# Regrouping of the edge list (122 groups, first-layer start at group 32), with spline-argument batching for a group count that is not a multiple of five, and retuned near-part pacing

A Trainium2 kernel in Tile, reviewed for correctness before it was run.

## The reference

~~~python
import numpy as np
import jax
import jax.numpy as jnp
def _softmax(x, axis=-1):
    return jax.nn.softmax(x, axis=axis)
def _gelu(x):
    return jax.nn.gelu(x, approximate=True)
def _silu(x):
    return jax.nn.silu(x)
def _sigmoid(x):
    return jax.nn.sigmoid(x)
def _layernorm(x, axis=-1, eps=1e-05):
    m = jnp.mean(x, axis=axis, keepdims=True)
    v = jnp.var(x, axis=axis, keepdims=True)
    return (x - m) / jnp.sqrt(v + eps)
def _scatter_add(tgt, idx, src, axis=0):
    return tgt.at[idx].add(src)
def _segment_sum(src, seg, n):
    return jax.ops.segment_sum(src, seg, n)
kernel_name = 'mk_gnn_resnorm_d2_gnn_r8_890f8f'
def setup_inputs(seed: int=0):
    np.random.seed(seed)
    _w = jnp.asarray
    def _rec_inputs():
        import jax
        import jax.numpy as jnp
        _gk = jax.random.key(seed)
        x = -0.0005121 + 1.001 * jax.random.normal(jax.random.fold_in(_gk, 1), (12500, 32), jnp.float32)
        src = jax.random.randint(jax.random.fold_in(_gk, 2), (400000,), 0, 12500, jnp.int32)
        dst = jax.random.randint(jax.random.fold_in(_gk, 3), (400000,), 0, 12500, jnp.int32)
        _o = jnp.argsort(dst, stable=True)
        src = src[_o]
        dst = dst[_o]
        edge_attr_2 = jax.random.uniform(jax.random.fold_in(_gk, 12), (400000, 2), jnp.float32, 0.0, 1)
        edge_type_8 = jax.random.randint(jax.random.fold_in(_gk, 14), (400000,), 0, 8, jnp.int32)
        return (x, src, dst, edge_attr_2, edge_type_8)
    x, src, dst, edge_attr_2, edge_type_8 = _rec_inputs()
    def _L0_gnn_setup():
        import jax, jax.numpy as jnp
        import numpy as np
        N_NODES = 12500
        N_EDGES = 400000
        IN_CH = 32
        OUT_CH = 32
        DIM = 2
        KSIZE = 3
        def _basis(pseudo):
            p = jnp.clip(pseudo, 0.0, 1.0)
            grid = jnp.linspace(0.0, 1.0, KSIZE, dtype=p.dtype)
            dist = jnp.abs(p[:, :, None] - grid[None, None, :])
            b = jnp.maximum(1.0 - dist * (KSIZE - 1), 0.0)
            basis = jnp.einsum('ea,eb->eab', b[:, 0], b[:, 1])
            return basis.reshape(p.shape[0], -1)
        key = jax.random.key(seed)
        k1, k2, k3, k4, k5, k6 = jax.random.split(key, 6)
        x = jax.random.normal(k1, (N_NODES, IN_CH), dtype=jnp.float32)
        pseudo = jax.random.uniform(k2, (N_EDGES, DIM), dtype=jnp.float32)
        weight = jax.random.normal(k3, (KSIZE * KSIZE, IN_CH, OUT_CH), dtype=jnp.float32) / np.sqrt(IN_CH)
        root_w = jax.random.normal(k4, (OUT_CH, IN_CH), dtype=jnp.float32) / np.sqrt(IN_CH)
        root_b = jax.random.normal(k5, (OUT_CH,), dtype=jnp.float32) * 0.01
        edge_index = jax.random.randint(k6, (2, N_EDGES), 0, N_NODES, dtype=jnp.int64)
        return {'x': x, 'pseudo': pseudo, 'weight': weight, 'root_w': root_w, 'root_b': root_b, 'edge_index': edge_index}
    _L0_gnn_all = _L0_gnn_setup()
    _L0_gnn_in = {k: v for k, v in _L0_gnn_all.items() if k in ('weight', 'root_w', 'root_b')}
    del _L0_gnn_all
    def _L1_gnn_setup():
        import jax, jax.numpy as jnp
        import numpy as np
        N_NODES = 6250
        N_EDGES = 200000
        D = 32
        NUM_BASES = 4
        NUM_RELATIONS = 8
        key = jax.random.key(seed)
        k = jax.random.split(key, 6)
        x = jax.random.normal(k[0], (N_NODES, D), dtype=jnp.float32)
        W = jax.random.normal(k[1], (NUM_BASES, D, D), dtype=jnp.float32) / np.sqrt(D)
        etw = jax.random.normal(k[2], (NUM_BASES, NUM_RELATIONS), dtype=jnp.float32)
        src = jax.random.randint(k[3], (N_EDGES,), 0, N_NODES, dtype=jnp.int32)
        dst = jax.random.randint(k[4], (N_EDGES,), 0, N_NODES, dtype=jnp.int32)
        edge_type = jax.random.randint(k[5], (N_EDGES,), 0, NUM_RELATIONS, dtype=jnp.int32)
        return {'x': x, 'W': W, 'edge_type_weight': etw, 'src': src, 'dst': dst, 'edge_type': edge_type}
    _L1_gnn_all = _L1_gnn_setup()
    _L1_gnn_in = {k: v for k, v in _L1_gnn_all.items() if k in ('W', 'edge_type_weight')}
    del _L1_gnn_all
    return {'x': x, 'src': src, 'dst': dst, 'edge_attr_2': edge_attr_2, 'edge_type_8': edge_type_8, 'L0_gnn_weight': _L0_gnn_in['weight'], 'L0_gnn_root_w': _L0_gnn_in['root_w'], 'L0_gnn_root_b': _L0_gnn_in['root_b'], 'L1_gnn_W': _L1_gnn_in['W'], 'L1_gnn_edge_type_weight': _L1_gnn_in['edge_type_weight']}
def reference(x, src, dst, edge_attr_2, edge_type_8, L0_gnn_weight, L0_gnn_root_w, L0_gnn_root_b, L1_gnn_W, L1_gnn_edge_type_weight):
    import jax
    import jax.numpy as jnp
    def _L0_gnn_ref(x, pseudo, weight, root_w, root_b, edge_index):
        import jax, jax.numpy as jnp
        import numpy as np
        N_NODES = 12500
        N_EDGES = 400000
        IN_CH = 32
        OUT_CH = 32
        DIM = 2
        KSIZE = 3
        def _basis(pseudo):
            p = jnp.clip(pseudo, 0.0, 1.0)
            grid = jnp.linspace(0.0, 1.0, KSIZE, dtype=p.dtype)
            dist = jnp.abs(p[:, :, None] - grid[None, None, :])
            b = jnp.maximum(1.0 - dist * (KSIZE - 1), 0.0)
            basis = jnp.einsum('ea,eb->eab', b[:, 0], b[:, 1])
            return basis.reshape(p.shape[0], -1)
        row, col = (edge_index[0], edge_index[1])
        basis = _basis(pseudo)
        messages = jnp.einsum('ek,ei,kio->eo', basis, x[row], weight)
        out = jnp.zeros((x.shape[0], weight.shape[2]), dtype=x.dtype).at[col].add(messages)
        degree = jnp.zeros((x.shape[0],), dtype=x.dtype).at[col].add(jnp.ones_like(col, dtype=x.dtype))
        out = out / jnp.maximum(degree, 1.0)[:, None]
        out = out + x @ root_w.T + root_b
        return out
    def _L1_gnn_ref(x, W, edge_type_weight, src, dst, edge_type):
        import jax, jax.numpy as jnp
        import numpy as np
        N_NODES = 6250
        N_EDGES = 200000
        D = 32
        NUM_BASES = 4
        NUM_RELATIONS = 8
        n_nodes = x.shape[0]
        num_bases = W.shape[0]
        out = jnp.zeros((n_nodes, W.shape[2]), dtype=x.dtype)
        x_src = x[src]
        for b in range(num_bases):
            m = x_src @ W[b]
            m = m * edge_type_weight[b][edge_type][:, None]
            out = out + jax.ops.segment_sum(m, dst, num_segments=n_nodes)
        return out
    edge_index = jnp.stack([src, dst])
    x = _layernorm(x + _L0_gnn_ref(x, edge_attr_2, L0_gnn_weight, L0_gnn_root_w, L0_gnn_root_b, edge_index), axis=-1)
    x = _layernorm(x + _L1_gnn_ref(x, L1_gnn_W, L1_gnn_edge_type_weight, src, dst, edge_type_8), axis=-1)
    return x
_drawn_inputs = setup_inputs
def setup_inputs(seed=0):
    import zlib
    import numpy as np
    out = dict(_drawn_inputs(seed))
    spreads = {}
    factors = {'L0_gnn_root_b': 5.814}
    for name, (base, spread) in spreads.items():
        noise = np.random.default_rng([zlib.crc32(name.encode()), seed]).standard_normal(out[name].shape)
        drawn = base * np.exp(spread * noise) if base else spread * noise
        out[name] = jnp.asarray(drawn.astype(out[name].dtype))
    for name, factor in factors.items():
        out[name] = (out[name] * factor).astype(out[name].dtype)
    return out
~~~

## The kernel before

This version passed the check below.

Parts that the change does not touch are left out, as marked.

~~~python
from contextlib import ExitStack
import concourse.bass as bass
import concourse.tile as tile
from concourse import mybir
from concourse.bass import ds
from concourse.masks import make_identity
from concourse._compat import with_exitstack
F32 = mybir.dt.float32
BF16 = mybir.dt.bfloat16
I16 = mybir.dt.int16
I32 = mybir.dt.int32
AF = mybir.ActivationFunctionType
ALU = mybir.AluOpType
AX = mybir.AxisListType
P = 128
EPS = 1e-5
@with_exitstack
def kernel_body(
    ctx: ExitStack,
    tc: tile.TileContext,
    x: bass.AP,
    src: bass.AP,
# ... lines 23 to 31 left out
):
    nc = tc.nc
    N, D = x.shape
    E = src.shape[0]
    K, NB, NR = w0.shape[0], w1.shape[0], etw.shape[1]
    CH, NG, G0 = 18, 120, 30
    GE = P * CH
    SUB = 6
    NS = CH // SUB
    PER = P * N // E
    T1 = E // P - NG * CH
    T0 = T1 + CH * G0
    N0 = PER * T1
    W0 = K * D
    W1 = NB * D
    KR = 96
    KJ = W0 // KR
    NW = (N + P - 1) // P
    TAIL = N - (NW - 1) * P
    WB = 4
    NQ = (NW + WB - 1) // WB
    STEP = PER * CH
    MAXR = STEP + 10
    BT, JQ, NN = 56, 14, 8
    QH, RR = JQ // 2, JQ * NN
    CUTS = (0, 2, 4, 7)
    NB0, NB1 = (T0 + BT - 1) // BT, (T1 + BT - 1) // BT
    FAR = 4.5
    CO, C1 = 5, 10
    CHS = 25
    NGS = E // (P * CHS)
    M3 = 3 * D
    B = 7
    BL = 3
    NBL = NW // B
    TG = P // NBL
    NTAB = (N + P + P - 1) // P * P
    DUMMY = NTAB - P
    assert NBL * B == NW
    assert 8 * NG <= GE // 2 and 1024 <= GE and PER * E == P * N and NGS * CHS * P == E and T1 > 0 and NS * SUB == CH
    assert DUMMY >= N and NG <= P and NTAB // P % 9 == 0 and G0 % CO == 0
    assert WB * JQ == BT and MAXR % 2 == 0 and 2 * SUB * D + MAXR <= 4 * P and KJ * MAXR + 6 * CH <= 4 * P and NB0 * BT * P <= E and RR <= P
    assert WB * D == P and NTAB >= NW * P and W1 == P
    SRC_UNIT = P * NR
    assert N * SRC_UNIT < 1 << 24
    const = ctx.enter_context(tc.tile_pool(name="const", bufs=1))
    keep = ctx.enter_context(tc.tile_pool(name="keep", bufs=1))
    dram = ctx.enter_context(tc.tile_pool(name="dram", bufs=1, space=bass.MemoryType.DRAM))
    work = ctx.enter_context(tc.tile_pool(name="work", bufs=2))
    hits = ctx.enter_context(tc.tile_pool(name="hits", bufs=2))
    sums = ctx.enter_context(tc.tile_pool(name="sums", bufs=14))
    near = ctx.enter_context(tc.tile_pool(name="near", bufs=1))
    node_ps = ctx.enter_context(tc.tile_pool(name="node_ps", bufs=1, space=bass.MemoryType.PSUM))
    near_ps = ctx.enter_context(tc.tile_pool(name="near_ps", bufs=1, space=bass.MemoryType.PSUM))
    def edge_ap(a, inner, g0, g1):
        n = P * CHS * inner
        return bass.AP(tensor=a.tensor, offset=a.offset + g0 * n,
                       ap=[[CHS * inner, P], [n, g1 - g0], [1, CHS * inner]])
    def gather(table, xg, idx):
        return nc.gpsimd.indirect_dma_start(
# ... lines 92 to 94 left out
    turns = phase1.enter_context(tc.tile_pool(name="turns", bufs=1))
    lay = phase1.enter_context(tc.tile_pool(name="lay", bufs=1))
    sort = phase0.enter_context(tc.tile_pool(name="sort", bufs=1))
    sort_ps = phase0.enter_context(
        tc.tile_pool(name="sort_ps", bufs=1, space=bass.MemoryType.PSUM))
    sortw = phase0.enter_context(tc.tile_pool(name="sortw", bufs=2))
    turn_ps = phase0.enter_context(
        tc.tile_pool(name="turn_ps", bufs=2, space=bass.MemoryType.PSUM))
    GH = GE // 2
    WIDE = 10 * 2 * P
    E1 = T1 * P
    keys = sort.tile([P, WIDE], F32, name="keys")
    args = sort.tile([P, 2, WIDE], F32, name="args")
    parts1 = keep.tile([P, NW * M3 + P - M3], BF16, name="x3_1")
    keys_d = parts1[:, NW * M3 - 2 * GE:NW * M3].bitcast(F32)
    args_d = sort.tile([P, 2, GE], F32, name="args_d")
    dst_g, src_g = [args[:, i, :GE].bitcast(I32) for i in range(2)]
    tmp_k = sort.tile([P, GH], F32, name="tmp_k")
    tmp_a = sort.tile([P, 2, GH], F32, name="tmp_a")
    tmp3 = [tmp_k, tmp_a[:, 0, :]]
    def load(q, t, a):
        for r in (slice(0, 112), slice(112, NG)):
            q.dma_start(t[r], a[r])
    load(nc.sync, dst_g, dst[E1:].rearrange("(g e) -> g e", e=GE))
    load(nc.scalar, src_g, src[E1:].rearrange("(g e) -> g e", e=GE))
    for h in range(2):
        load(nc.sync, tmp3[h].bitcast(I32), edge_type[E1:].rearrange("(g h e) -> g h e", h=2, e=GH)[:, h])
    src_16 = sort.tile([P, GE], I16, name="src_16")
    nc.gpsimd.tensor_copy(src_16[:NG], src_g[:NG])
    attr_g = [args_d[:, h, :].rearrange("p (e i) -> p e i", i=2) for h in range(2)]
    for h in range(2):
        load(nc.scalar, attr_g[h],
             edge_attr[E1:, :].rearrange("(g h e) i -> g h e i", h=2, e=GH)[:, h])
    ident = const.tile([P, P], F32)
    make_identity(nc, ident)
    ones = const.tile([P, P], F32)
    nc.vector.memset(ones, 1.0)
    cols = const.tile([P, 3 * P], F32)
# ... lines 133 to 135 left out
    row = const.tile([P, 1], F32)
    nc.gpsimd.iota(row, pattern=[[1, 1]], base=0, channel_multiplier=1,
                   allow_small_or_imprecise_dtypes=True)
    node = const.tile([P, NW], F32)
    nc.gpsimd.iota(node, pattern=[[P, NW]], base=0, channel_multiplier=1,
                   allow_small_or_imprecise_dtypes=True)
    eps = const.tile([P, 1], F32)
    nc.vector.memset(eps, EPS)
    knot = const.tile([P, 3], F32)
    for k in range(3):
        nc.vector.memset(knot[:, k:k + 1], -0.5 * k)
    rw = work.tile([P, P], F32, name="n_xT")
# ... lines 148 to 150 left out
    bias = const.tile([P, D], F32)
    nc.sync.dma_start(bias, bass.AP(tensor=root_b.tensor, offset=root_b.offset,
                                    ap=[[0, P], [1, D]]))
    xr = keep.tile([P, NQ * WB, D], F32, name="xr")
# ... lines 155 to 157 left out
    w0_sb = const.tile([P, KJ, D + 1], F32)
# ... lines 159 to 161 left out
    w1_sb = const.tile([W1, D], F32)
    nc.sync.dma_start(w1_sb, w1.rearrange("b i o -> (b i) o"))
    etw_sb = const.tile([P, NB, NR], F32)
    nc.sync.dma_start(etw_sb.rearrange("p b r -> p (b r)"),
                      bass.AP(tensor=etw.tensor, offset=etw.offset, ap=[[0, P], [1, NB * NR]]))
    add3 = const.tile([P, D], BF16)
# ... lines 168 to 170 left out
    def wide(name="wg"):
        return node_ps.tile([P, 4 * P], F32, name=name)
    in_order = keep.tile([P, 3 * CH * NG], BF16, name="in_order")
    rel_s = in_order[:, :2 * CH * NG].rearrange("p (c g i) -> p c g i", c=CH, i=2)
    typ_s = in_order[:, 2 * CH * NG:].rearrange("p (c g) -> p c g", c=CH)
    col_b = const.tile([P, MAXR], BF16)
    nc.vector.tensor_copy(col_b, col[:, :MAXR])
    least = const.tile([P, 1], F32)
    nc.vector.tensor_reduce(least[:NG], dst_g[:NG], axis=AX.X, op=ALU.min)
    limit = const.tile([P, 1], F32)
    nc.vector.tensor_scalar(limit[:NG], least[:NG], -1.0, 0.5 - MAXR, op0=ALU.mult, op1=ALU.add)
    beyond = const.tile([P, 1], F32)
    def signs(of, bias, scale, total):
        t = in_order[:NG, :GE]
        nc.scalar.activation(t, of[:NG], AF.Sign, bias=bias, scale=scale, accum_out=total)
    signs(dst_g, limit[:NG], 1.0, beyond[:NG])
    rwT = const.tile([P, P], F32)
    place_of = const.tile([P, NG], F32)
    unfit = const.tile([1, 1], F32)
# ... lines 190 to 195 left out
    def astray(off, want, base, shape, n):
        t = work.tile(shape, F32, name=f"st_t{shape[1]}")[:n]
# ... lines 198 to 205 left out
    def fits():
        diag = work.tile([P, P], F32, name="n_o")[:, :NG]
# ... lines 208 to 211 left out
        odd = const.tile([P, 1], F32)
        nc.vector.tensor_scalar(odd[:NG], beyond[:NG], 1.0 - GE, None, op0=ALU.is_gt)
        off, want = [const.tile([P, 1], F32, name=n) for n in ("off", "want")]
        nc.vector.tensor_scalar(want[:NG], row[:NG], float(STEP), float(N0), op0=ALU.mult,
# ... lines 216 to 220 left out
        nc.vector.tensor_copy(unfit, odd_ps[:1, :1])
    nc.vector.tensor_scalar(keys[:NG, :GE], dst_g[:NG], least[:NG], None, op0=ALU.subtract)
    nc.vector.scalar_tensor_tensor(keys[:NG, :GE], src_g[:NG], float(P), keys[:NG, :GE], op0=ALU.mult,
                                   op1=ALU.add)
    for h in range(2):
# ... lines 226 to 228 left out
    for h in range(2):
        for i in range(2):
            nc.vector.tensor_scalar(args[:NG, i, h * GH:(h + 1) * GH], attr_g[h][:NG, :, i], 0.0,
                                    1.0, op0=ALU.max, op1=ALU.min)
    above = sort_ps.tile([P, GH], F32, name="above")
    FEW = 8
    stages = [(p, q) for p in [1 << i for i in range(11, -1, -1)]
              for q in [0] + [1 << i for i in range(11, -1, -1) if 1 << i > p]
              if q - p <= FAR * p * (GE / p) ** 0.5]
    def pairs(p, q):
        d, r, w = q - p if q else p, p if q else 0, 2 * p
        full, n = divmod(GE - d - r, w)
        out_ = []
        if n >= p:
            full, n = full + 1, 0
        def run(m, n):
# ... lines 245 to 247 left out
            out_.append((n, (n,), of))
        if full and (full + q // w) * w > WIDE:
            full -= 1
            run(full, p)
# ... lines 252 to 263 left out
    def pairs_d(p, q):
        L, M = GE // FEW, FEW // (2 * p)
# ... lines 266 to 293 left out
    def stage(p, q):
        ks, as_, pairs_ = (keys, args, pairs) if p >= FEW else (keys_d, args_d, pairs_d)
        ks, as_ = ks[:NG], as_[:NG]
        at = 0
        for n, shape, of in pairs_(p, q):
# ... lines 299 to 314 left out
            at += n
        assert at <= GH
    def digits(t):
        return t[:NG, :GE].rearrange("q (u v) -> q u v", u=FEW)
    def places(t):
        return t[:NG, :GE].rearrange("q (v u) -> q u v", u=FEW)
    def by_digits():
        h = FEW // 2
        nc.vector.tensor_copy(digits(keys_d)[:, :h], places(keys)[:, :h])
        nc.scalar.activation(digits(keys_d)[:, h:], places(keys)[:, h:], AF.Copy)
        nc.scalar.activation(digits(args_d[:, 0]), places(args[:, 0]), AF.Copy)
        nc.scalar.activation(digits(args_d[:, 1]), places(args[:, 1]), AF.Copy)
    def by_places():
        nc.scalar.activation(places(keys), digits(keys_d), AF.Copy)
        nc.vector.tensor_copy(places(args[:, 0]), digits(args_d[:, 0]))
        nc.scalar.activation(places(args[:, 1]), digits(args_d[:, 1]), AF.Copy)
    fall = const.tile([P, 1], F32)
    def falls():
        d = keys_d[:NG, :GE - 1]
        nc.vector.tensor_tensor(d, keys[:NG, 1:GE], keys[:NG, :GE - 1], op=ALU.subtract)
        nc.scalar.activation(d, d, AF.Relu, scale=-1.0, accum_out=fall[:NG])
    def fallen():
# ... lines 337 to 339 left out
    def stretch(m):
        def place(m, sign):
            q = P * m / N
            return GE * q + sign * (5.0 * (GE * q * (1 - q)) ** 0.5 + 2)
        return (max(0, int(place(m, -1))) // 4 * 4 if m else 0,
                (int(place(m + 1, 1)) + 4) // 4 * 4)
# ... lines 346 to 348 left out
    WS = off_[B]
    AHEAD = -at_[0][0]
    LONG = AHEAD + at_[B - 1][1]
    BANK = 1 << 9
    assert all(at_[j][1] >= at_[j + 1][0] for j in range(B - 1)) and LONG + AHEAD <= BANK
    counts = sort.tile([P, NW + 1], F32, name="counts")
    thr = sort.tile([P, NW], F32, name="thr")
# ... lines 356 to 358 left out
    PIECES = [(k * NBL // 4, (k + 1) * NBL // 4) for k in range(4)]
    PB = max(k1 - k0 for k0, k1 in PIECES)
    PW = PB * WS
    assert PB <= 4
    PAD = 512
    begin_d = dram.tile([NG, NBL, 4], I32, name="begin_d")
    seg = dram.tile([NG * NBL, 2], F32, name="seg")
    ROWS = TG * NBL
    NT = (NG + TG - 1) // TG
    begin = const.tile([P, NT, 2], F32)
    lo = const.tile([P, B], F32)
    hi = const.tile([P, B], F32)
    first = const.tile([P, NT], I32)
# ... lines 372 to 374 left out
    edges = const.tile([P, 1], F32)
    nc.vector.tensor_scalar(edges, row, float(GE), None, op0=ALU.mult)
    def counted():
# ... lines 378 to 381 left out
        out_, t = [sort.tile([P, NBL, B], F32, name=n) for n in ("outside", "rel_to")]
        far = sort.tile([P, 2], F32, name="far")
# ... lines 384 to 394 left out
        place = sort.tile([P, NBL], F32, name="place")
# ... lines 396 to 400 left out
        p_i = sort.tile([P, NBL, 4], I32, name="p_i")
# ... lines 402 to 408 left out
        sg = sort.tile([P, NBL, 2], F32, name="sg")
# ... lines 410 to 418 left out
    src_s = dram.tile([PAD + NG * GE + PAD, 1], I32, name="src_s")
    slots = [dram.tile([min(TG, NG - t * TG) * NBL, WS], I16, name=f"slots{t}") for t in range(NT)]
# ... lines 421 to 432 left out
    def turned(t, c0, n):
        pt = turn_ps.tile([P, 4 * P], F32, name="turned")
# ... lines 435 to 450 left out
    def spline(pool, a, c, co, b1):
        t = pool.tile([P, 3, c * 2], F32, name=f"sp_t{c}")
# ... lines 453 to 455 left out
        b0 = pool.tile([P, 3, c], F32, name=f"sp_b{c}")
# ... lines 457 to 463 left out
    def outers(pool, c, n):
        out_ = [pool.tile([P, c, W0 + 1], F32, name=f"outer{c}_{i}") for i in range(n)]
# ... lines 466 to 473 left out
    def weighing(layer, agg, r):
        k, n = (KR + 1, KJ) if layer == 0 else (W1, 1)
        s = work.tile([P, KJ * MAXR], F32, name="agg_sb")
# ... lines 477 to 488 left out
    def root(q, load=False):
# ... lines 490 to 502 left out
        xT = work.tile([P, P], F32, name="n_xT")
# ... lines 504 to 508 left out
    def layernorm(h, o, w):
        m = work.tile([P, WB], F32, name="ln_m")
# ... lines 511 to 513 left out
        sq = work.tile([P, WB, D], F32, name="ln_sq")
        nc.scalar.activation(sq[:, :w, :], h, AF.Square)
        v = work.tile([P, WB], F32, name="ln_v")
# ... lines 517 to 531 left out
    x3 = [parts_tile(t) for t in
          (turns.tile([P, NW * M3 + P - M3], BF16, name="x3_0"), parts1)]
# ... lines 534 to 541 left out
    def finish0(q, total, parts=True):
# ... lines 543 to 545 left out
        deg = work.tile([P, WB], F32, name="n_deg")
# ... lines 547 to 555 left out
    def finish1(q, total):
# ... lines 557 to 560 left out
        o = work.tile([P, P], F32, name="n_o").rearrange("p (w d) -> p w d", d=D)
# ... lines 562 to 566 left out
    def finisher(which):
        width = D + 1 if which == 0 else D
        rows, fin, both, ready = {}, [], {}, set()
        NB_, T_, GF = (NB0, T0, G0) if which == 0 else (NB1, T1, 0)
# ... lines 571 to 584 left out
        def some(q, k, ws, final):
            fresh = q not in both
            if fresh:
                both[q] = node_ps.tile([P, WB * (D + 1) + WB * D], F32, name="n_sum")
# ... lines 589 to 591 left out
            hit = hits.tile([P, 3 * P], F32, name="n_hit")
# ... lines 593 to 626 left out
    def lay_out(t):
        n = min(TG, NG - t * TG) * NBL
        got = lay.tile([P, LONG], I32, name="lay_got", bufs=2)
        def fetch():
            fetched[0] = gather(src_s[:, :], got[:n], first[:n, t:t + 1])
        def put():
            own = lay.tile([P, WS], I16, name="lay_own", bufs=2)
# ... lines 634 to 641 left out
    near_rel = dram.tile([NB1, P, BT], F32, name="near_rel")
    near_key = dram.tile([NB1, P, BT], I32, name="near_key")
    nid = keep.tile([P, NB0 + 1, WB], F32, name="nid")
    based = keep.tile([P, NB0], F32, name="based")
    wide_of = keep.tile([P, NB0], F32, name="wide_of")
    z_dram = dram.tile([NW * P * NR, D], F32, name="z_dram")
    ones_b = const.tile([P, 1], BF16)
    nc.vector.memset(ones_b, 1.0)
    half = const.tile([P, 1], F32)
    nc.vector.memset(half, -0.5 * (NN - 1))
    ge = const.tile([P, WB + 1], F32)
    for j in range(WB + 1):
        nc.vector.tensor_scalar(ge[:, j:j + 1], row, float(JQ * j), None, op0=ALU.is_ge)
    mask4 = const.tile([P, WB], F32)
    nc.vector.tensor_tensor(mask4, ge[:, :WB], ge[:, 1:], op=ALU.subtract)
    turn_of = const.tile([P, 1], F32)
    nc.vector.tensor_reduce(turn_of, ge[:, 1:WB], axis=AX.X, op=ALU.add)
    nc.vector.scalar_tensor_tensor(turn_of, turn_of, -float(JQ), row, op0=ALU.mult, op1=ALU.add)
    pick = const.tile([P, JQ, NN], F32)
# ... lines 661 to 663 left out
    n8_i = const.tile([P, 1], I32)
    nc.vector.tensor_copy(n8_i, row)
    nc.vector.tensor_scalar(n8_i, n8_i, NN - 1, None, op0=ALU.bitwise_and)
    n8 = const.tile([P, 1], F32)
    nc.vector.tensor_copy(n8, n8_i)
    block0 = const.tile([P, K, WB, D], F32)
# ... lines 670 to 672 left out
    mix = const.tile([P, 2, NR * D], F32)
    nc.gpsimd.memset(mix, 0.0)
    etw_p = const.tile([P, NR], F32)
# ... lines 676 to 679 left out
    def node_weights():
        one_d = const.tile([P, D], F32, name="one_d")
# ... lines 682 to 684 left out
        for r in range(NR):
            t = sortw.tile([P, WB, D], F32, name="sp_h")
# ... lines 687 to 693 left out
    def make_z(q):
        q0, w = q * WB, min(WB, NW - q * WB)
        xT = {}
        def turn():
# ... lines 698 to 700 left out
            xT[0] = near.tile([P, P], F32, name="n_xT")
            nc.scalar.activation(xT[0][:w * D, :], ps_[:w * D, :P], AF.Copy)
        def times(a, n):
# ... lines 704 to 708 left out
            z = near.tile([P, 2 * NR * D], F32, name="n_z")
# ... lines 710 to 717 left out
    class Near:
        COST = 1.28
        LEAD = 2
        def __init__(self, which):
# ... lines 722 to 726 left out
            self.units = [(b, h) for b in self.order for h in range(2)]
            self.degree, self.held = {}, None
            self.xg, self.of, self.loaded, self.idx, self.rel = {}, {}, {}, None, None
            self.steps, self.late, self.total, self.taken, self.time = [], [], 0, 0, 0.0
            self.behind = None
        def start(self):
# ... lines 733 to 738 left out
            for u in range(self.LEAD):
                for s in range(len(CUTS) - 1):
                    self.fetch(u, s)
            self.steps = [(i, s) for i in range(len(self.units)) for s in range(len(CUTS) - 1)]
            self.total = len(self.steps)
        def load(self, b):
            ld = near.tile([BT, 3, P], I32, name="n_ld", bufs=2)
            at = near.tile([BT, P, 2], F32, name="n_at", bufs=2)
# ... lines 747 to 752 left out
        def prepare(self, b):
            if self.which:
                idx, rel = self.idx[:, b, :], self.rel[:, b, :]
                hot = near.tile([P, BT, NN], F32, name="n_hot", bufs=3)
# ... lines 757 to 762 left out
            f = near.tile([BT, 3, P], F32, name="n_f")
# ... lines 764 to 777 left out
            for T_, NB_, slot in ((T0, NB0, b), (T1, NB1, NB0)):
                if slot == NB0 and b != NB1 - 1:
                    continue
                own = near.tile([BT, 1], F32, name="n_base", bufs=2)
# ... lines 782 to 787 left out
                m = near.tile([BT, WB], F32, name="n_m", bufs=2)
# ... lines 789 to 798 left out
            idx = near.tile([P, BT], I32, name="n_idx", bufs=3)
            nc.scalar.activation(turned_(idx), rows_(ps_, 0), AF.Copy)
            hot = near.tile([P, BT, NN], F32, name="n_hot", bufs=3)
# ... lines 802 to 806 left out
            flat = near.tile([P, BT, NN], BF16, name="n_flat")
# ... lines 808 to 813 left out
            self.degree[b] = near.tile([P, WB], F32, name="n_degree", bufs=3)
            nc.scalar.activation(self.degree[b][:RR], ps_[:RR, c0:c0 + WB], AF.Copy)
            uv = near.tile([P, 2 * BT], F32, name="n_uv")
# ... lines 817 to 820 left out
            if b < NB1:
                rel = near.tile([P, BT], F32, name="n_rel")
                nc.scalar.activation(turned_(rel), rows_(ps_, 1), AF.Copy)
                nc.sync.dma_start(near_rel[b], rel)
                key = near.tile([P, BT], I32, name="n_key")
                nc.scalar.activation(turned_(key), rows_(ps_, 4), AF.Copy)
                nc.sync.dma_start(near_key[b], key)
            t = near.tile([P, 3, 2 * BT], F32, name="n_t")
# ... lines 829 to 831 left out
            basis = near.tile([P, K, BT], F32, name="n_basis", bufs=2)
# ... lines 833 to 842 left out
        def release(self):
            with tc.issue_after(fetched[0].ins):
                held, self.held = self.held, None
                for u, s in held:
                    self.fetch(u, s)
        def fetch(self, u, s):
            b, h = self.units[u]
            if self.held is not None:
                self.held.append((u, s))
                return
            if s == 0:
                self.xg[u] = near.tile([P, QH, WB, D], F32, name="n_xg", bufs=self.LEAD + 1)
# ... lines 855 to 861 left out
        def step(self, i, s):
            b, h = self.units[i]
            if h == 0 and s == 1 and self.which == 0:
                k = self.order.index(b) + 3
                if k < self.NB:
# ... lines 867 to 872 left out
            if self.which == 0:
                w = near.tile([P, 3 * WB, K, NN], F32, name="n_w", bufs=2)
# ... lines 875 to 878 left out
            if s == 0 and (h == 0 or self.which == 0):
                self.bank = near_ps.tile([P, QH * K * NN], F32, name="n_bank")
# ... lines 881 to 892 left out
            if qb == QH:
                self.xg.pop(i)
                if self.which == 0:
                    if h == 0:
                        self.agg = near.tile([P, K, RR], F32, name="n_agg")
# ... lines 898 to 906 left out
        def weigh(self, b):
            _, hot, _ = self.of.pop(b)
            if b in self.edge:
                r = near.tile([P, WB, D + 1], F32, name="n_re", bufs=NEDGE)
            else:
                r = near.tile([P, WB, D + 1], F32, name="n_r", bufs=NROWS)
# ... lines 913 to 919 left out
            else:
                s = near.tile([P, P], F32, name="n_xT")[:, :RR]
# ... lines 922 to 928 left out
        def cost(self):
            s = self.steps[0][1]
            return self.COST * WB * (CUTS[s + 1] - CUTS[s])
        def one(self):
            if self.late:
                self.late.pop(0)()
            if self.steps:
                self.step(*self.steps.pop(0))
                self.taken += 1
        def spend(self, us):
            self.time += us
            while self.steps and self.time >= self.cost():
                self.time -= self.cost()
                self.one()
# ... lines 943 to 945 left out
        def run(self, at, of):
            if at == 0:
                self.first = self.taken
            left = self.total - self.first
            lag, end = PACE[self.which]
            while self.steps and (self.taken - self.first) * (of - lag - end) < (at - lag) * left:
                self.one()
        def flush(self):
            while self.steps or self.late:
                self.one()
    ends = [finisher(0), finisher(1)]
    def near_fits():
        want = near.tile([P, NB0], F32, name="n_want")[:BT]
        nc.gpsimd.iota(want, pattern=[[PER * BT, NB0]], base=0, channel_multiplier=PER,
                       allow_small_or_imprecise_dtypes=True)
        off = near.tile([P, NB0], F32, name="n_off")[:BT]
        astray(off, want, based[:BT], [P, NB0], BT)
        nc.vector.tensor_tensor(off, off, wide_of[:BT], op=ALU.add)
        odd = near.tile([P, 1], F32, name="n_odd")[:BT]
# ... lines 965 to 968 left out
    NEDGE, NROWS = max(len(e[3]) for e in ends), 4
    PACE = ((9, 4), (28, 2))
    args_t = dram.tile([NG // CO, P, 2 * CH * CO], F32, name="args_t")
    co_d = dram.tile([(NG + C1 - 1) // C1, P, NB * CH * C1], F32, name="co_d")
    assert NG % CO == 0
    def layer(which):
        NSRC, NONE, NOUT, LAG = ((2, 3, 3, 1), (4, 5, 4, 2))[which]
        KK = K if which == 0 else NB
        GF = G0 if which == 0 else 0
        parts = x3[which][0]
        with ExitStack() as stack:
            srcs = stack.enter_context(tc.tile_pool(name="srcs", bufs=NSRC))
            ones_ = stack.enter_context(tc.tile_pool(name="onehots", bufs=NONE))
            rows_y = stack.enter_context(tc.tile_pool(name="rows_y", bufs=1))
            prods = stack.enter_context(tc.tile_pool(name="prods", bufs=NOUT))
            heads = stack.enter_context(tc.tile_pool(name="heads", bufs=2))
            outs = stack.enter_context(tc.tile_pool(name="outs", bufs=1))
            cos1 = stack.enter_context(tc.tile_pool(name="cos1", bufs=1))
            ps = stack.enter_context(tc.tile_pool(name="ps1", bufs=1, space=bass.MemoryType.PSUM))
            ps2 = stack.enter_context(tc.tile_pool(name="ps2", bufs=1, space=bass.MemoryType.PSUM))
            ps3 = stack.enter_context(tc.tile_pool(name="ps3", bufs=1, space=bass.MemoryType.PSUM))
            rows, done, fin, _ = ends[which]
            wide_y = KR + 1 if which == 0 else W1
            products = [outs.tile([P, SUB, wide_y], F32, name=f"outer_{i}") for i in range(NOUT)]
# ... lines 993 to 995 left out
            NYT = 2
            yts = [rows_y.tile([P, GE + LONG], BF16, name=f"yt_{i}") for i in range(NYT)]
            for t in yts:
                (nc.vector if which else nc.gpsimd).memset(t, 0.0)
            banks = [ps3.tile([P, BANK], F32, name=f"bank_{i}") for i in range(3)]
            for t in banks:
                nc.vector.memset(t, 0.0)
            y_bank = ps2.tile([P, 4 * P], F32, name="y")
            ys = y_bank[:, :2 * SUB * D].rearrange("p (i c d) -> p i c d", i=2, c=SUB)
            sum_bank = ps.tile([P, 4 * P], F32, name="agg")
            if which == 0:
                b0_ps = sum_bank[:, KJ * MAXR:KJ * MAXR + 6 * CH].rearrange(
                    "p (i k c) -> p i k c", i=2, k=3)
            else:
# ... lines 1010 to 1013 left out
            def load_args(g0):
                if g0 < NG:
                    a = cos1.tile([P, 2, CH, CO], F32, name="co_a", bufs=2)
                    nc.sync.dma_start(a.rearrange("p i c o -> p (i c o)"), args_t[g0 // CO])
                    loaded.append(a)
            def splines(g0):
                if g0 == GF:
                    load_args(g0)
                load_args(g0 + CO)
                args_s = loaded.pop(0)
                b = [cos1.tile([P, 3, CH, CO], F32, name=f"co_b{i}", bufs=2) for i in range(2)]
# ... lines 1025 to 1028 left out
                nc.scalar.activation(b[1], b[1], AF.Relu, bias=1.0, scale=-2.0)
                for i in range(CO):
                    co_of[g0 + i] = [t[:, :, :, i] for t in b]
            def first_spline(g):
                nc.scalar.activation(b0_ps[:, g % 2], co_of[g][0], AF.Relu, bias=1.0, scale=-2.0)
                co_of[g] = [t.rearrange("p k c -> p c k") for t in (b0_ps[:, g % 2], co_of[g][1])]
            def mixed(g0):
                n = min(C1, NG - g0)
                co, eq = {}, {}
                def begin_co():
                    co[0] = cos1.tile([P, NB, CH, C1], F32, name="co_1")
                    if n < C1:
                        nc.vector.memset(co[0][:, :, :, n:], 0.0)
                def of_type(r):
                    eq[0] = cos1.tile([P, CH, C1], F32, name="eq")
                    nc.vector.tensor_scalar(eq[0][:, :, :n], typ_s[:, :, g0:g0 + n], float(r),
                                            None, op0=ALU.is_equal)
                def add(r, b):
# ... lines 1047 to 1051 left out
                def store_co():
                    nc.sync.dma_start(co_d[g0 // C1], co[0].rearrange("p b c g -> p (b c g)"))
                todo = [begin_co]
                for r in range(NR):
# ... lines 1056 to 1058 left out
            def load_co(g0):
                if g0 < NG:
                    co = cos1.tile([P, NB, CH, C1], F32, name="co", bufs=2)
                    nc.sync.dma_start(co.rearrange("p b c g -> p (b c g)"), co_d[g0 // C1])
                    loaded.append(co)
            def along(g, s):
                if which and g % C1 == 0 and s == 0:
                    if g == 0:
                        load_co(0)
# ... lines 1068 to 1071 left out
                if which == 0 and (g, s) == (GF, 0):
                    splines(g)
                    first_spline(g)
                if which == 0 and s == 1 and (g + 1) % CO == 0 and g + 1 < NG:
                    splines(g + 1)
                if which == 0 and s == NS - 1 and g + 1 < NG:
                    first_spline(g + 1)
                if which == 0:
                    for _ in range((len(ahead) + (NG - g) * NS - s - 1) // ((NG - g) * NS - s)):
                        ahead.pop(0)()
            def take(g):
# ... lines 1083 to 1085 left out
                def block(k):
                    for k0, k1 in PIECES:
                        if k == k0:
                            n = (k1 - k0) * WS
                            sl = srcs.tile([P, PW], I16, name="sl")
# ... lines 1091 to 1094 left out
                            hd = heads.tile([1, 4], I32, name="hd")
                            nc.sync.dma_start(hd, begin_d[g:g + 1, k0, :])
                            with tc.issue_after(moves[-2].ins) if len(moves) > 1 else ExitStack():
                                _, v = nc.values_load_multi_w_load_instructions(
                                    hd[:, :k1 - k0], engines=[mybir.EngineType.Activation],
                                    min_val=0, max_val=GE * BANK + AHEAD,
                                    skip_runtime_bounds_check_because="counted, and bounded")
                            begins.update(zip(range(k0, k1), v))
                            s = ones_.tile([P, PW], BF16, name="s")
# ... lines 1104 to 1116 left out
                    to, place = [nc.s_assert_within(
                        e, 0, top, skip_runtime_bounds_check_because="counted, and bounded")
                        for e, top in ((v >> 9, GE), (v & (BANK - 1), AHEAD))]
                    moves.append(nc.scalar.activation(
                        yt[:M3, ds(to, LONG)], bank[:M3, ds(place, LONG)], AF.Copy))
                return [lambda k=k: block(k) for k in range(NBL)], yt
            def use(g, yt):
                agg, hots = {}, {}
                def product(s):
# ... lines 1126 to 1134 left out
                    if which == 0:
                        hot = prods.tile([P, SUB, MAXR], BF16, name="hot_b", bufs=2)
                        spread = prods.tile([P, SUB, 3, MAXR], F32, name="hot")
                        b0, b1 = [v[:, cs] for v in co_of[g]]
                    else:
                        hot = spread = prods.tile([P, SUB, MAXR], F32, name="hot")
# ... lines 1141 to 1154 left out
                def add(s):
# ... lines 1156 to 1158 left out
                    for c in range(SUB):
                        k = s * SUB + c
                        v = hot[:, c].rearrange("p a m -> p (a m)") if which == 0 else hot[:, c, :]
                        near.behind = nc.tensor.matmul(agg[0], t[:, c, :], v, start=(k == 0),
                                                       stop=(k == CH - 1)).ins
                    if s == NS - 1:
                        rows[g] = sums.tile([P, D + 1], F32, name="rows")
# ... lines 1166 to 1168 left out
                def piece(s):
                    if late:
                        late.pop(0)()
                    near.run((g - GF) * NS + s, (NG - GF) * NS)
                    for _ in range(1 + (len(fin) > 12)):
                        if fin:
# ... lines 1175 to 1180 left out
            last, left, laying, late, due, moves = {}, [], [], [], [], []
            near = steps[which]
            if which:
                near.idx = cos1.tile([P, NB1, BT], I32, name="near_i")
                nc.sync.dma_start(near.idx, near_key.rearrange("b p t -> p b t"))
                near.rel = cos1.tile([P, NB1, BT], F32, name="near_r")
                nc.sync.dma_start(near.rel, near_rel.rearrange("b p t -> p b t"))
                near.start()
            if which == 0:
                for g0 in range(0, NG, C1):
                    ahead.extend(mixed(g0))
            top = (GF + TG - 1) // TG
            order_t = list(range(top + 1, NT)) + list(range(GF // TG)) if which == 0 else []
            for g in range(GF, NG + 1):
                if order_t and not laying:
                    laying.extend(lay_out(order_t.pop(0)))
                if laying and last and (g - GF) % 2 == 1:
                    with tc.issue_after(last[0].ins):
                        laying.pop(0)()
# ... lines 1200 to 1202 left out
                for i, f in enumerate(new):
                    f()
                    while j < m and (j + 1) * n <= (i + 1) * m:
                        left[j]()
                        j += 1
# ... lines 1208 to 1214 left out
            near.flush()
            assert not laying and not order_t and not ahead
            while fin:
                fin.pop(0)()
    others = [turn_root, fits, node_weights]
    for q in range(NQ):
        others.append(lambda q=q: split(x3[0][1], q * WB, min(WB, NW - q * WB),
                                        xr[:, q * WB:min(q * WB + WB, NW), :],
                                        sortw.tile([P, WB, D], F32, name="sp_h")
                                        [:, :min(WB, NW - q * WB), :]))
        others.append(lambda q=q: root(q))
    to_count = list(range(1, NW))
    steps = [Near(0), Near(1)]
    steps[0].start()
    spare = 0
    costs = [sum(n * 0.0081 + 0.6 for n, *_ in (pairs if p >= FEW else pairs_d)(p, q))
             for p, q in stages]
    every = sum(n + 256 for p, q in stages for n, *_ in (pairs if p >= FEW else pairs_d)(p, q))
    every = 0.88 * every / (NW - 1)
    for i, (p, q) in enumerate(stages):
        if p < FEW and stages[i - 1][0] >= FEW:
            by_digits()
        stage(p, q)
# ... lines 1238 to 1241 left out
        if sum(costs[i:]) < 45 and steps[0].held is None:
            steps[0].held = []
        steps[0].spend(costs[i])
        spare += sum(n + 256 for n, *_ in (pairs if p >= FEW else pairs_d)(p, q))
        while spare >= every and to_count:
            spare -= every
            with tc.issue_after(copied[0].ins):
# ... lines 1249 to 1256 left out
    by_places()
    laid = [lay_out(t) for t in range(G0 // TG, (G0 + TG - 1) // TG + 1)]
    for i in range(3):
        for f in laid:
            f[i]()
    steps[0].release()
    args_b = args_d.rearrange("p i e -> p (i e)")[:, :NG * 2 * CH].rearrange(
        "p (b i c o) -> p b i c o", i=2, c=CH, o=CO)
    for c in range(0, CH, 4):
        n = min(4, CH - c)
        turn_keys(c, n)
        for i in range(2):
            nc.scalar.activation(args_b[:, :, i, c:c + n, :].rearrange("p b c o -> p c b o"),
                                 turned(args[:, i], c, n).rearrange("p (c b o) -> p c b o", c=n, o=CO),
                                 AF.Copy)
    for b in range(NG // CO):
        nc.sync.dma_start(args_t[b], args_b[:, b].rearrange("p i c o -> p (i c o)"))
    falls()
    ends[0][2].append(fallen)
# ... lines 1276 to 1280 left out
    again = const.tile([1, 1], I32)
    nc.vector.tensor_scalar(again, unfit, 0.5, None, op0=ALU.is_gt)
    tab0 = dram.tile([NTAB, D + 1], F32, name="tab0")
    tab1 = dram.tile([NTAB, D], F32, name="tab1")
    x1_dram = dram.tile([N, D], F32, name="x1_dram")
    ZR = NTAB // P // 9
    slow = ctx.enter_context(tc.tile_pool(name="slow", bufs=1))
    slow_ps = ctx.enter_context(tc.tile_pool(name="slow_ps", bufs=1, space=bass.MemoryType.PSUM))
    one = outers(slow, 1, 1)
    before = slow.tile([P, P], F32, name="l_before")
    nc.vector.tensor_scalar(before, col, row, None, op0=ALU.is_lt)
    dummy = slow.tile([P, 1], F32, name="l_dummy")
    nc.vector.tensor_scalar(dummy, row, float(DUMMY), None, op0=ALU.add)
    src_a = slow.tile([P, NGS * CHS], I32, name="l_src_a")
    dst_a = slow.tile([P, NGS * CHS], I32, name="l_dst_a")
    typ_a = slow.tile([P, NGS * CHS], I32, name="l_typ_a")
    attr_a = slow.tile([P, NGS * CHS * 2], F32, name="l_attr_a")
    def weighing_(layer, agg, r):
        width, kr, kj = (W0 + 1, KR, KJ) if layer == 0 else (W1, W1, 1)
        s = slow.tile([P, W0 + 1], F32, name="agg_sb")[:, :width]
# ... lines 1301 to 1303 left out
        def turn():
# ... lines 1305 to 1307 left out
            sT = at[1] = slow.tile([P, KJ, P], F32, name="aggT")[:kr, :kj]
# ... lines 1309 to 1321 left out
    def chunk(which, i, table, tab):
        at = slow.tile([P, 1], I32, name="l_src")
        nc.vector.tensor_copy(at, src_a[:, ds(i, 1)])
        to = slow.tile([P, 1], F32, name="l_dst")
        nc.vector.tensor_copy(to, dst_a[:, ds(i, 1)])
        xg = slow.tile([P, 1, D], F32, name="l_xg")
        gather(table, xg[:, 0, :], at)
        t = one[0]
        if which == 0:
            a = slow.tile([P, 2], F32, name="l_attr")
            nc.vector.tensor_scalar(a, attr_a[:, ds(i * 2, 2)], 0.0, 1.0, op0=ALU.max, op1=ALU.min)
            co = slow.tile([P, 1, K], F32, name="l_co0")
            b1 = slow.tile([P, 3, 1], F32, name="l_b1")
            spline(slow, a, 1, co, b1)
            outer(t, co, xg, 1, K)
        else:
            y = slow.tile([P, 1], F32, name="l_typ")
            nc.vector.tensor_copy(y, typ_a[:, ds(i, 1)])
            oh = slow.tile([P, NR], F32, name="l_oh")
            nc.vector.tensor_scalar(oh, col[:, :NR], y, None, op0=ALU.is_equal)
            pr = slow.tile([P, NB, NR], F32, name="l_pr")
            nc.vector.tensor_tensor(pr, oh[:, None, :].to_broadcast([P, NB, NR]), etw_sb,
                                    op=ALU.mult)
            co = slow.tile([P, 1, NB], F32, name="l_co1")
# ... lines 1346 to 1349 left out
        same = slow.tile([P, P], F32, name="l_same")
        nc.vector.tensor_scalar(same, keyT[:, :P], to, None, op0=ALU.is_equal)
        earlier = slow.tile([P, P], F32, name="l_earlier")
        nc.vector.tensor_tensor(earlier, same, before, op=ALU.mult)
        first_ = slow.tile([P, 1], F32, name="l_first")
        nc.vector.tensor_reduce(first_, earlier, axis=AX.X, op=ALU.max)
        nc.vector.tensor_scalar(first_, first_, -1.0, 1.0, op0=ALU.mult, op1=ALU.add)
        goes = slow.tile([P, 1], I32, name="l_idx")
# ... lines 1358 to 1360 left out
        agg = slow_ps.tile([P, W0 + 1], F32, name="l_agg")
        nc.tensor.matmul(agg[:, :width], same, t[:, 0, :width], start=True, stop=True)
        r = slow.tile([P, D + 1 if which == 0 else D], F32, name=f"l_row{which}")
# ... lines 1364 to 1367 left out
    def from_table(q, tab, width):
        q0, w = q * WB, min(WB, NW - q * WB)
        t = slow.tile([P, WB * (D + 1) + WB * D], F32, name="l_sum")
# ... lines 1371 to 1375 left out
    with tc.For_i(0, count, 1) as _:
# ... lines 1377 to 1380 left out
        zero = slow.tile([P, ZR * (D + 1)], F32, name="l_zero")
# ... lines 1382 to 1395 left out
_INS = ['x', 'src', 'dst', 'edge_attr_2', 'edge_type_8', 'L0_gnn_weight', 'L0_gnn_root_w',
        'L0_gnn_root_b', 'L1_gnn_W', 'L1_gnn_edge_type_weight']
_OUTS = [((12500, 32), 'float32')]
def kernel(**inputs):
# ... lines 1400 to 1404 left out
    nc = _bacc.Bacc("TRN2", target_bir_lowering=False, num_devices=1)
    arrays, args = {}, []
    for name in _INS:
        a = _np.ascontiguousarray(inputs[name])
        arrays[f"in_{name}_dram"] = a
        args.append(nc.dram_tensor(f"in_{name}_dram", a.shape, _mybir.dt.from_np(a.dtype), kind="ExternalInput").ap())
    for i, (shape, dtype) in enumerate(_OUTS):
        dt = _mybir.dt.from_np(_np.dtype(dtype))
        args.append(nc.dram_tensor(f"out_{i}_dram", shape, dt, kind="ExternalOutput").ap())
    with _tile.TileContext(nc) as tc:
        kernel_body(tc, *args)
    r = _run(nc, [arrays], core_ids=[0])
    got = tuple(r.results[0][f"out_{i}_dram"] for i in range(len(_OUTS)))
    return got[0]
~~~

## The change

The change moves 36 edge chunks of the second layer from the gathered "near" path to the sorted group path. `NG` goes from 120 to 122 and `G0` from 30 to 32, so the first layer's split at `T0` stays where it was and the second layer has one near block fewer. Spline arguments are still staged through DRAM in batches of `CO = 5`. The batch count is now rounded up to `NCO`, and the first batch may start before `GF`. The near steps of the first layer are spread over more of the loop, and their gathers are held back for a shorter time before the sort ends.

~~~diff
--- before.py
+++ after.py
@@ -33,9 +33,9 @@
     nc = tc.nc
     N, D = x.shape
     E = src.shape[0]
     K, NB, NR = w0.shape[0], w1.shape[0], etw.shape[1]
-    CH, NG, G0 = 18, 120, 30
+    CH, NG, G0 = 18, 122, 32
     GE = P * CH
     SUB = 6
     NS = CH // SUB
     PER = P * N // E
@@ -57,8 +57,9 @@
     CUTS = (0, 2, 4, 7)
     NB0, NB1 = (T0 + BT - 1) // BT, (T1 + BT - 1) // BT
     FAR = 4.5
     CO, C1 = 5, 10
+    NCO = (NG + CO - 1) // CO
     CHS = 25
     NGS = E // (P * CHS)
     M3 = 3 * D
     B = 7
@@ -68,9 +69,9 @@
     NTAB = (N + P + P - 1) // P * P
     DUMMY = NTAB - P
     assert NBL * B == NW
     assert 8 * NG <= GE // 2 and 1024 <= GE and PER * E == P * N and NGS * CHS * P == E and T1 > 0 and NS * SUB == CH
-    assert DUMMY >= N and NG <= P and NTAB // P % 9 == 0 and G0 % CO == 0
+    assert DUMMY >= N and NG <= P and NTAB // P % 9 == 0 and NCO * CO * CH <= GE
     assert WB * JQ == BT and MAXR % 2 == 0 and 2 * SUB * D + MAXR <= 4 * P and KJ * MAXR + 6 * CH <= 4 * P and NB0 * BT * P <= E and RR <= P
     assert WB * D == P and NTAB >= NW * P and W1 == P
     SRC_UNIT = P * NR
     assert N * SRC_UNIT < 1 << 24
@@ -966,12 +967,11 @@
         ps_ = wide()
         nc.tensor.matmul(ps_[:1, :1], odd, ones[:BT, :1], start=True, stop=True)
         nc.vector.tensor_tensor(unfit, unfit, ps_[:1, :1], op=ALU.add)
     NEDGE, NROWS = max(len(e[3]) for e in ends), 4
-    PACE = ((9, 4), (28, 2))
-    args_t = dram.tile([NG // CO, P, 2 * CH * CO], F32, name="args_t")
+    PACE = ((0, 2), (28, 2))
+    args_t = dram.tile([NCO, P, 2 * CH * CO], F32, name="args_t")
     co_d = dram.tile([(NG + C1 - 1) // C1, P, NB * CH * C1], F32, name="co_d")
-    assert NG % CO == 0
     def layer(which):
         NSRC, NONE, NOUT, LAG = ((2, 3, 3, 1), (4, 5, 4, 2))[which]
         KK = K if which == 0 else NB
         GF = G0 if which == 0 else 0
@@ -1016,9 +1016,9 @@
                     a = cos1.tile([P, 2, CH, CO], F32, name="co_a", bufs=2)
                     nc.sync.dma_start(a.rearrange("p i c o -> p (i c o)"), args_t[g0 // CO])
                     loaded.append(a)
             def splines(g0):
-                if g0 == GF:
+                if g0 <= GF:
                     load_args(g0)
                 load_args(g0 + CO)
                 args_s = loaded.pop(0)
                 b = [cos1.tile([P, 3, CH, CO], F32, name=f"co_b{i}", bufs=2) for i in range(2)]
@@ -1069,9 +1069,9 @@
                     co = loaded.pop(0)
                     for i in range(min(C1, NG - g)):
                         co_of[g + i] = co[:, :, :, i].rearrange("p k c -> p c k")
                 if which == 0 and (g, s) == (GF, 0):
-                    splines(g)
+                    splines(g // CO * CO)
                     first_spline(g)
                 if which == 0 and s == 1 and (g + 1) % CO == 0 and g + 1 < NG:
                     splines(g + 1)
                 if which == 0 and s == NS - 1 and g + 1 < NG:
@@ -1238,9 +1238,9 @@
         for _ in range(1 if i < 3 else 2):
             if others:
                 with tc.issue_after(copied[0].ins):
                     others.pop(0)()
-        if sum(costs[i:]) < 45 and steps[0].held is None:
+        if sum(costs[i:]) < 18 and steps[0].held is None:
             steps[0].held = []
         steps[0].spend(costs[i])
         spare += sum(n + 256 for n, *_ in (pairs if p >= FEW else pairs_d)(p, q))
         while spare >= every and to_count:
@@ -1259,18 +1259,21 @@
     for i in range(3):
         for f in laid:
             f[i]()
     steps[0].release()
-    args_b = args_d.rearrange("p i e -> p (i e)")[:, :NG * 2 * CH].rearrange(
+    args_b = args_d.rearrange("p i e -> p (i e)")[:, :NCO * CO * 2 * CH].rearrange(
         "p (b i c o) -> p b i c o", i=2, c=CH, o=CO)
     for c in range(0, CH, 4):
         n = min(4, CH - c)
         turn_keys(c, n)
         for i in range(2):
-            nc.scalar.activation(args_b[:, :, i, c:c + n, :].rearrange("p b c o -> p c b o"),
-                                 turned(args[:, i], c, n).rearrange("p (c b o) -> p c b o", c=n, o=CO),
-                                 AF.Copy)
-    for b in range(NG // CO):
+            t = turned(args[:, i], c, n).rearrange("p (c g) -> p c g", c=n)
+            m = NG // CO * CO
+            nc.scalar.activation(args_b[:, :m // CO, i, c:c + n, :].rearrange("p b c o -> p c b o"),
+                                 t[:, :, :m].rearrange("p c (b o) -> p c b o", o=CO), AF.Copy)
+            if m < NG:
+                nc.scalar.activation(args_b[:, m // CO, i, c:c + n, :NG - m], t[:, :, m:], AF.Copy)
+    for b in range(NCO):
         nc.sync.dma_start(args_t[b], args_b[:, b].rearrange("p i c o -> p (i c o)"))
     falls()
     ends[0][2].append(fallen)
     phase0.close()
~~~

## The check

The check is the build for the chip, then a run in the instruction-level simulator with its race detector on. The run must end, and the outputs must be finite and agree with the reference within bounds. The ways it can end:

A. it passes
B. a data race: two accesses to the same memory (SBUF, PSUM or DRAM) that nothing orders, a PSUM bank conflict among them
C. a semaphore race: a wait that different increments can meet, or an increment or clear that is not ordered with a wait and can change what the wait sees
D. deadlock or hang: instructions wait on each other for ever, whether the build finds the cycle, the simulator stops, or the run times out
E. NaN or inf turns up in an output or on the way
F. wrong values: finite, but they differ from the reference by more than the check allows
G. a read of memory that was never written or still holds another tile's data, or an access out of bounds
H. the build refuses the kernel: no space, an operand or instruction that the hardware rules do not allow, or a check of the builder such as low-precision accumulation
I. the chip stops the program with an error

## The review, before the run

**Least trusted: the padding of the last argument batch.** `NCO = (122 + 4) // 5 = 25`, so `args_b` covers 25·5·36 = 4500 of the 4608 columns of `args_d`. The bound `NCO * CO * CH <= GE` holds (2250 ≤ 2304).

The main copy fills batches 0 to 23 (`m = 120`). The remainder copy writes `args_b[:, m // CO, i, c:c + n, :NG - m]`, which is o = 0 and 1 of batch 24. Nothing in the new code writes o = 2, 3, 4 of that batch.

The DMA `nc.sync.dma_start(args_t[b], args_b[:, b]...)` then reads all 180 columns of batch 24 on all 128 partitions. These are flat columns 4320 to 4499, inside `args_d[:, 1]`.

- Partitions 0 to 121: the padding holds finite leftovers. `load` fills `slice(0, 112)` and `slice(112, NG)`, and `digits` writes `t[:NG, :GE]`.
- Partitions 122 to 127: every shown writer of `args_d` stops at `NG` (`attr_g` loads, `as_[:NG]`, `digits`). The padding there, 6 partitions × 2 × 18 × 3 words, has never been written.

With `NG = 120` there was no padding, so the old code never read such a word. The sibling staging in `mixed` clears its tail before storing: `if n < C1: nc.vector.memset(co[0][:, :, :, n:], 0.0)`. `args_b` has no counterpart.

The unwritten words go to `args_t[24]`, come back as `co_a` through `load_args(120)`, and pass through full-tile arithmetic including `nc.scalar.activation(b[1], b[1], AF.Relu, ...)`. They end in `co_of[122..124]`, which no group uses. The output would therefore be right, but the simulator sees a read of unwritten memory and NaN on the way.

**Batch indexing.** `splines(32 // 5 * 5)` is `splines(30)`. `g0 <= GF` loads batch 6 and then batch 7, and pops batch 6. g = 34 calls `splines(35)`, which fails the `<=` test and loads only the next batch. g = 119 calls `splines(120)`, `load_args(125)` does nothing, and batch 24 is popped. Loads and pops balance.

**Partition of the edges.** `T1 = 3125 - 2196 = 929` and `T0 = 929 + 576 = 1505`, unchanged. The group boundaries are the old ones plus two groups in front. `E - E1 = 281088 = 122·2304`. Node starts agree: 3716 + 72·32 = 6020.

**Near blocks.** `NB1` is 17, with 33 valid chunks in the last one. Partial and empty quarters already occurred (13 of 56 in the old layer 1, 49 of 56 in layer 0). The masking lines are not shown.

**Laying out.** `NT` stays 14, `top` stays 4, and tiles 3 and 4 are laid first. Tile 5 is needed at g = 45, offset 13, and is laid by about offset 7. Twelve tiles need 36 pops and 45 odd offsets exist, so the closing assert holds.

**Coefficient mixing.** Thirteen batches, the last with n = 2. `co_d` and `min(C1, NG - g)` round correctly, and the loop drains `ahead` to zero.

**Pacing and holding.** `of` stays 270. With `(0, 2)` the near steps end at 268 and `flush` takes the rest. The last sort stage should cost roughly 10 to 12 by the formula, so `held` is a list before `release`. A shorter hold leaves fewer fetches outstanding than the lead of two units allows. No new slot cycle is visible.

**PSUM and shapes.** `turned` uses at most 4·122 = 488 of 512 columns. The two remainder shapes agree, [P, n, 2]. Banks and accumulation groups are unchanged.

**Space.** `in_order` grows by 216 bytes per partition and `place_of` by 8. The layer-1 near tables shrink by 448. A small risk remains because the total is not visible.

**Ordering.** All new accesses are on tracked tiles. The ACT copies precede the DMA through ordinary dependencies on `args_d`. No manual semaphore is added.

Chances: A 0.27, B 0.02, C 0.01, D 0.04, E 0.23, F 0.03, G 0.35, H 0.04, I 0.01.

Forecast: G

## The result

The version read memory that it had not written, or went out of bounds.

~~~text
RuntimeError: Attempt to read data for sbuf tensor args_d_102 (id: 9) accessed memory that's partially uninitialized
~~~

## The repair

A later version passed the same check. Against the failing version:

~~~diff
--- before.py
+++ after.py
@@ -962,19 +962,19 @@
         off = near.tile([P, NB0], F32, name="n_off")[:BT]
         astray(off, want, based[:BT], [P, NB0], BT)
         nc.vector.tensor_tensor(off, off, wide_of[:BT], op=ALU.add)
         odd = near.tile([P, 1], F32, name="n_odd")[:BT]
         nc.vector.tensor_reduce(odd, off, axis=AX.X, op=ALU.add)
         ps_ = wide()
         nc.tensor.matmul(ps_[:1, :1], odd, ones[:BT, :1], start=True, stop=True)
         nc.vector.tensor_tensor(unfit, unfit, ps_[:1, :1], op=ALU.add)
     NEDGE, NROWS = max(len(e[3]) for e in ends), 4
-    PACE = ((0, 2), (28, 2))
+    PACE = ((0, 2), (26, 2))
     args_t = dram.tile([NCO, P, 2 * CH * CO], F32, name="args_t")
     co_d = dram.tile([(NG + C1 - 1) // C1, P, NB * CH * C1], F32, name="co_d")
     def layer(which):
         NSRC, NONE, NOUT, LAG = ((2, 3, 3, 1), (4, 5, 4, 2))[which]
         KK = K if which == 0 else NB
         GF = G0 if which == 0 else 0
         parts = x3[which][0]
         with ExitStack() as stack:
             srcs = stack.enter_context(tc.tile_pool(name="srcs", bufs=NSRC))
@@ -1256,18 +1256,20 @@
     order_src()
     by_places()
     laid = [lay_out(t) for t in range(G0 // TG, (G0 + TG - 1) // TG + 1)]
     for i in range(3):
         for f in laid:
             f[i]()
     steps[0].release()
     args_b = args_d.rearrange("p i e -> p (i e)")[:, :NCO * CO * 2 * CH].rearrange(
         "p (b i c o) -> p b i c o", i=2, c=CH, o=CO)
+    if NG % CO:
+        nc.gpsimd.memset(args_b[:, NG // CO], 0.0)
     for c in range(0, CH, 4):
         n = min(4, CH - c)
         turn_keys(c, n)
         for i in range(2):
             t = turned(args[:, i], c, n).rearrange("p (c g) -> p c g", c=n)
             m = NG // CO * CO
             nc.scalar.activation(args_b[:, :m // CO, i, c:c + n, :].rearrange("p b c o -> p c b o"),
                                  t[:, :, :m].rearrange("p c (b o) -> p c b o", o=CO), AF.Copy)
             if m < NG:
~~~

## Which parts matter

Each of these was run through the same check:

- only the part of the repair at lines 971 to 971 (from `PACE = ((0, 2), (28, 2))`) of the failing version: read memory that it had not written, or went out of bounds, as before
- only the part of the repair at lines 1265 to 1265 (from `for c in range(0, CH, 4):`) of the failing version: passed the check

## Why

**The fault.** The change raises `NG` to 122, which is not a multiple of `CO = 5`, and rounds the batch count up: `NCO = (NG + CO - 1) // CO` = 25. Batches 0 to 23 hold groups 0 to 119. Batch 24 holds two real groups, 120 and 121, and three padding places.

The view `args_b` lies over `args_d`, a single-buffer tile `[P, 2, GE]`. Its new writers are the two activations:

- `args_b[:, :m // CO, i, c:c + n, :]` with `m = 120` fills batches 0 to 23 on all 128 partitions.
- `args_b[:, m // CO, i, c:c + n, :NG - m]` fills places 0 and 1 of batch 24 on all 128 partitions.

Places 2, 3 and 4 of batch 24 get no write here. They are flat columns within 4320 to 4499, inside `args_d[:, 1]`. Earlier writers in the printed code reach only partitions below `NG`: the loads use `slice(0, 112)` and `slice(112, NG)`, `stage` narrows with `as_[:NG]`, and `digits` returns `t[:NG, :GE]`. Partitions 0 to 121 therefore hold old sort data in the padding. Partitions 122 to 127 hold nothing: 6 · 2 · 18 · 3 = 648 words never written.

The loop `for b in range(NCO):` then issues `nc.sync.dma_start(args_t[b], ...)`. At b = 24 it reads all 180 columns of the batch on all 128 partitions. That gives the message: the tensor is `args_d_102`, and the memory read is "partially uninitialized". With `NG = 120` there were 24 full batches and no padding.

**The repair.** The insertion before the copy loop, `if NG % CO:` with `nc.gpsimd.memset(args_b[:, NG // CO], 0.0)`, clears batch 24 on every partition. The copies then overwrite places 0 and 1. Tile orders the overlapping writes and the later DMA read, because all of them touch the tracked tile `args_d`. This part alone passed the check.

The other part, `PACE = ((0, 2), (26, 2))`, failed as before when applied alone. It changes only the pacing of the second layer's near steps and has nothing to do with the fault.

The memset is a cure: every word that the DMA reads now has a defined value. The padding values do not matter to the result. In the code shown they become `co_of[122]` to `co_of[124]`, and `first_spline` is called for `GF` and then for `g + 1` where `g + 1 < NG`, so never for those places. Clearing places 2 to 4 alone should also serve (not run). Storing only the real places of the last batch would not be enough by itself, because `load_args` reads the whole of `args_t[g0 // CO]` back and would then read DRAM words that nothing wrote.

**Not settled.** The message names neither the instruction nor the address. That the read lies in batch 24 follows from the part run, since the memset touches nothing else. That the unwritten words are on partitions 122 to 127 follows from the slices; no run shows it.

## On a chip

Probably only the checker objects: in the code shown, the stray words reach only spline coefficients of groups 122 to 124, which do not exist, so a chip would copy and compute on leftover bytes without using them. This rests on the kernel's code, part of which is left out; no run on a chip is shown.

## The review in hindsight

The review was right, and the failing buffer was the one it trusted least. The deciding step was to compare partition ranges as well as columns: "every shown writer of `args_d` stops at `NG`", set against a DMA that reads batch 24 "on all 128 partitions". Stopping at the columns could have found old but finite sort data on partitions 0 to 121 and closed the suspicion wrongly. The comparison with `mixed`, which clears its tail before the store, supported the finding.

The review also separated a harmless value from a refused read: it said the output would be right and still chose G. Its chance of 0.23 for E belonged to the same cause. The printed error shows the read itself was refused first.

## What to carry to other kernels

When a count stops being a multiple of its batch size, find every transfer that still moves whole batches and list who writes the padding places. Do this for partitions as well as columns: a reused tile may have been filled only up to the old row limit, while a transposed view is read on all 128. Clear the padding before the store, even where nothing uses its values.
